# A change to a kernel

A Trainium2 kernel in Tile for eight cores. Each change is traced through the code before it is run; then its result is given, and at the end why.

## The inputs

From the reference program:

~~~python
kernel_name = 'mk_rec_standalone_d1_rec_r8_ec5f32'
_drawn_inputs = setup_float32
def setup_float32(seed: int=0):
    np.random.seed(seed)
    _w = jnp.asarray
    def _rec_inputs():
        import jax
        import jax.numpy as jnp
        _rk = jax.random.key(0)
        r_x0 = jax.random.bernoulli(jax.random.fold_in(_rk, 1), 1e-05, (1024, 12500)).astype(jnp.float32)
        r_x1 = jax.random.bernoulli(jax.random.fold_in(_rk, 2), 2e-05, (1024, 6250)).astype(jnp.float32)
        r_x2 = jax.random.bernoulli(jax.random.fold_in(_rk, 3), 5e-05, (1024, 2500)).astype(jnp.float32)
        r_x3 = jax.random.bernoulli(jax.random.fold_in(_rk, 4), 0.0001, (1024, 1250)).astype(jnp.float32)
        r_x4 = jax.random.bernoulli(jax.random.fold_in(_rk, 5), 0.0002, (1024, 625)).astype(jnp.float32)
        r_x5 = jax.random.bernoulli(jax.random.fold_in(_rk, 6), 0.0005, (1024, 250)).astype(jnp.float32)
        r_x6 = jax.random.bernoulli(jax.random.fold_in(_rk, 7), 0.001, (1024, 1000)).astype(jnp.float32)
        r_x7 = jax.random.bernoulli(jax.random.fold_in(_rk, 8), 0.002, (1024, 500)).astype(jnp.float32)
        r_x8 = jax.random.bernoulli(jax.random.fold_in(_rk, 9), 0.005, (1024, 200)).astype(jnp.float32)
        r_x9 = jax.random.bernoulli(jax.random.fold_in(_rk, 10), 0.01, (1024, 100)).astype(jnp.float32)
        return (r_x0, r_x1, r_x2, r_x3, r_x4, r_x5, r_x6, r_x7, r_x8, r_x9)
    r_x0, r_x1, r_x2, r_x3, r_x4, r_x5, r_x6, r_x7, r_x8, r_x9 = _rec_inputs()
    def _L0_rec_setup():
        import jax, jax.numpy as jnp
        import numpy as np
        VOCABS = [12500, 6250, 2500, 1250, 625, 250, 1000, 500, 200, 100]
        BATCH = 1024
        EMB_DIM = 64
        key = jax.random.key(0)
        inp = {}
        for i, v in enumerate(VOCABS):
            key, k_idx, k_w = jax.random.split(key, 3)
            idx = jax.random.randint(k_idx, (BATCH,), 0, v)
            inp[f'x{i}'] = jax.nn.one_hot(idx, v, dtype=jnp.float32)
            inp[f'w{i}'] = jax.random.normal(k_w, (v, EMB_DIM), dtype=jnp.float32) * 0.05
        return inp
    _L0_rec_all = _L0_rec_setup()
    _L0_rec_in = {k: v for k, v in _L0_rec_all.items() if k in ('w0', 'w1', 'w2', 'w3', 'w4', 'w5', 'w6', 'w7', 'w8', 'w9')}
    del _L0_rec_all
    return {'r_x0': r_x0, 'r_x1': r_x1, 'r_x2': r_x2, 'r_x3': r_x3, 'r_x4': r_x4, 'r_x5': r_x5, 'r_x6': r_x6, 'r_x7': r_x7, 'r_x8': r_x8, 'r_x9': r_x9, 'L0_rec_w0': _L0_rec_in['w0'], 'L0_rec_w1': _L0_rec_in['w1'], 'L0_rec_w2': _L0_rec_in['w2'], 'L0_rec_w3': _L0_rec_in['w3'], 'L0_rec_w4': _L0_rec_in['w4'], 'L0_rec_w5': _L0_rec_in['w5'], 'L0_rec_w6': _L0_rec_in['w6'], 'L0_rec_w7': _L0_rec_in['w7'], 'L0_rec_w8': _L0_rec_in['w8'], 'L0_rec_w9': _L0_rec_in['w9']}
def setup_float32(seed=0):
    import zlib
    import numpy as np
    out = dict(_drawn_inputs(seed))
    spreads = {}
    factors = {}
    for name, (base, spread) in spreads.items():
        noise = np.random.default_rng([zlib.crc32(name.encode()), seed]).standard_normal(out[name].shape)
        drawn = base * np.exp(spread * noise) if base else spread * noise
        out[name] = jnp.asarray(drawn.astype(out[name].dtype))
    for name, factor in factors.items():
        out[name] = (out[name] * factor).astype(out[name].dtype)
    return out
def setup_inputs():
    return {k: jnp.asarray(v).astype(jnp.bfloat16) for k, v in setup_float32(0).items()}
~~~

## The kernel

This version passes the check below.

~~~python
import numpy as np
from concourse import bass, mybir
from concourse.libnrt import PhysicalAddress, get_dma_mask_from_physical, logical_to_physical_core_id
BF = mybir.dt.bfloat16
F32 = mybir.dt.float32
U32 = mybir.dt.uint32
ET = mybir.EngineType
ACTF = mybir.ActivationFunctionType
ALU = mybir.AluOpType
V = [12500, 6250, 2500, 1250, 625, 250, 1000, 500, 200, 100]
NH = 8
XW = 896
NXT = 4
NPS = 3
END = 1000
def input_shard_spec():
    return {}
class Part:
    def __init__(self, table, off, g0, starts, width, lo=0, hi=None):
        self.t, self.off, self.g0, self.starts, self.width = table, off, g0, starts, width
        self.lo, self.hi = lo, hi
def plan(rank):
    if rank == 0:
        segs = [(0, 5), (320, 5)]
        parts = [(0, 0, 0, [9940 + 640 * g for g in range(4)], 640)]
    elif rank <= 5:
        segs = [(0, 4), (256, 4), (512, 5)]
        base, wd, t = {1: (0, 828, 0), 2: (3312, 828, 0), 3: (6624, 829, 0), 4: (0, 782, 1), 5: (3122, 782, 1)}[rank]
        parts = [(t, 0, 0, [base + wd * g for g in range(4)], wd)]
    elif rank == 6:
        segs = [(0, 5), (320, 5), (640, 4)]
        parts = [
            (2, 0, 0, [0, 620, 1240, 1860], 640),
            (7, 640, 0, [0, 248], 256),
            (8, 640, 2, [0], 256),
            (9, 640, 3, [0], 100),
        ]
    else:
        segs = [(0, 5), (320, 5), (640, 4)]
        parts = [
            (3, 0, 0, [0, 310, 620, 930], 320),
            (4, 320, 0, [0, 310], 320),
            (5, 320, 2, [0], 256),
            (6, 640, 0, [0, 248, 496, 744], 256),
        ]
    return segs, parts
SLOTS = {
    6: [(2, [(0, 0, 128), (1, 0, 128)]), (7, [(2, 0, 64)]), (8, [(2, 64, 32)]), (9, [(2, 96, 32)])],
    7: [(3, [(0, 0, 128)]), (4, [(1, 0, 64)]), (5, [(1, 64, 32)]), (6, [(2, 0, 128)])],
}
SENDS = {6: [(0, 1, 192), (1, 3, 512)], 7: [(0, 4, 256)]}
def x_loads(rank, h):
    segs, parts = plan(rank)
    out = []
    for t, off, g0, starts, wd in parts:
        stride = starts[1] - starts[0] if len(starts) > 1 else 0
        groups = [(g0, starts, wd)]
        if h == NH - 1 and starts[-1] + wd > V[t]:
            groups = [(g0, starts[:-1], wd)] if len(starts) > 1 else []
            groups.append((g0 + len(starts) - 1, starts[-1:], V[t] - starts[-1]))
        for gg, ss, ww in groups:
            mine = [i for i, (c, n) in enumerate(segs) if c < off + ww and off < c + 64 * n]
            cuts = [[i] for i in mine]
            if rank == 6 and 0 < h < NH - 1:
                cuts = [mine]
            for cut in cuts:
                a = max(off, segs[cut[0]][0])
                c, n = segs[cut[-1]]
                b = min(off + ww, c + 64 * n)
                out.append((cut, t, a, gg, len(ss), stride, ss[0] + a - off, b - a))
    return out
def x_pads(rank, h):
    segs, _ = plan(rank)
    width = segs[-1][0] + 64 * segs[-1][1]
    holes = []
    for g in range(4):
        cov = sorted((a, a + wd) for _, _, a, gg, ng, _, _, wd in x_loads(rank, h) if gg <= g < gg + ng)
        at = 0
        for a, b in cov + [(width, width)]:
            if a > at:
                holes.append([g, 1, at, a])
            at = max(at, b)
    if {(a, b) for _, _, a, b in holes} and all((0, 1) and sum(1 for q in holes if q[2:] == p[2:]) == 4 for p in holes):
        return [[0, 4, a, b] for a, b in sorted({(a, b) for _, _, a, b in holes})]
    return holes
def w_plan(rank):
    segs, parts = plan(rank)
    loads, zeroed = [], set()
    for t, off, g0, starts, wd in parts:
        for si, (c, n) in enumerate(segs):
            if not (c < off + wd and off < c + 64 * n):
                continue
            run, lo = 2 * n, c - off
            if len(starts) < 4:
                zeroed.add(si)
            todo = []
            for g, s in enumerate(starts):
                dup = max(0, min(starts[g - 1] + wd, V[t]) - s - lo) if g else 0
                rows = min(V[t] - s - lo, 32 * run)
                assert dup % run == 0
                if dup or rows < 32 * run:
                    zeroed.add(si)
                todo.append((dup // run, rows // run, rows % run))
            g = 0
            while g < len(starts):
                e = g
                while e < len(starts) and todo[e][:2] == todo[g][:2]:
                    e += 1
                r0, r1, _ = todo[g]
                d = starts[1] - starts[0] if len(starts) > 1 else 0
                if (r0, r1) == (0, 32):
                    loads.append((si, g0 + g, e - g, 0, 32, t, starts[g] + lo, d, run))
                elif r1 > r0:
                    for k in range(g, e):
                        loads.append((si, g0 + k, 1, r0, r1 - r0, t, starts[k] + lo + r0 * run, 0, run))
                for k in range(g, e):
                    if todo[k][2]:
                        loads.append((si, g0 + k, 1, r1, 1, t, starts[k] + lo + r1 * run, 0, todo[k][2]))
                g = e
    return loads, zeroed
def phys_of(logical, node):
    return PhysicalAddress.from_phys(logical_to_physical_core_id(logical, node, trn_type="TRN2"), node_id=node)
class Track:
    def __init__(self, engines, sems):
        self.e, self.s = engines, sems
        self.n = {k: 0 for k in engines}
        self.seen = {k: {} for k in engines}
        self.wr, self.rd = {}, {}
    def wait(self, eng, token, **kw):
        sem, val, name = token
        if self.seen[eng].get(name, 0) < val:
            self.e[eng].wait_ge(sem, val, **kw)
            self.seen[eng][name] = val
    def mark(self, key, token):
        self.wr.setdefault(key, []).append(token)
    def need(self, eng, reads, writes, strict=False):
        toks = []
        for k in reads:
            toks += self.wr.get(k, [])
        for k in writes:
            toks += [t for t in self.wr.get(k, []) + self.rd.get(k, []) if strict or t[2] != eng]
        best = {}
        for t in toks:
            if t[2] == eng == "pe":
                continue
            if t[1] > best.get(t[2], (None, 0, None))[1]:
                best[t[2]] = t
        for t in best.values():
            self.wait(eng, t)
    def op(self, eng, fn, reads=(), writes=(), more=False):
        self.need(eng, reads, writes)
        inst = fn()
        self.n[eng] += 1
        inst.then_inc(self.s[eng], 1)
        tok = (self.s[eng], self.n[eng], eng)
        for k in writes:
            if more:
                self.wr.setdefault(k, []).append(tok)
            else:
                self.wr[k] = [tok]
                self.rd[k] = []
        for k in reads:
            self.rd.setdefault(k, []).append(tok)
        return tok
    def close(self):
        for k, e in self.e.items():
            left = END - self.n[k]
            assert left > 0
            e.drain().then_inc(self.s[k], left)
def kernel(tc, ins, outs):
    nc = tc.nc
    xs = [ins[f"r_x{i}"] for i in range(10)]
    ws = [ins[f"L0_rec_w{i}"] for i in range(10)]
    out = outs[0]
    eye_dram = nc.inline_tensor(np.eye(128).astype(mybir.dt.np(BF)), name="eyes")
    def dram(t, offset, pattern):
        return bass.AP(t.tensor if hasattr(t, "tensor") else t, offset, pattern)
    import contextlib
    with contextlib.ExitStack() as st:
        pool = st.enter_context(tc.sbuf_pool(name="sb", bufs=1))
        pps = st.enter_context(tc.psum_pool(name="pps", bufs=1))
        x = [pool.tile([128, 4 * XW], BF, name=f"x{h}") for h in range(NH)]
        w = pool.tile([128, 14 * 128], BF, name="w")
        wm = pool.tile([128, 3 * 640], BF, name="wm")
        w2 = pool.tile([128, 14 * 128], BF, name="wsq")
        xt = [pool.tile([128, 14 * 128], F32, name=f"xt{i}") for i in range(NXT)]
        x2 = [pool.tile([128, 14 * 256], BF, name=f"xsq{i}") for i in range(NXT)]
        eye = pool.tile([128, 128], BF, name="eye")
        raw = [pool.tile([128, 384], BF, name=f"raw{b}") for b in range(NH)]
        stg = [pool.tile([128, 896], BF, name=f"stg{b}") for b in range(NH)]
        ot = [pool.tile([128, 704], BF, name=f"ot{b}") for b in range(NH)]
        tq = [pool.tile([128, 192], F32, name=f"tq{i}") for i in range(2)]
        ps = [pps.tile([128, 1024], F32, name=f"ps{i}") for i in range(NPS)]
        red = pps.tile([128, 1024], F32, name="red")
        E = {"sp": nc.sync, "act": nc.scalar, "pool": nc.gpsimd, "dve": nc.vector, "pe": nc.tensor}
        S = {k: tc.alloc_semaphore(f"s_{k}", fresh=True) for k in E}
        sx = {(h, s): tc.alloc_semaphore(f"sx{h}_{s}", fresh=True) for h in range(NH) for s in range(3)}
        sw = [tc.alloc_semaphore(f"sw{s}", fresh=True) for s in range(3)]
        swp = [tc.alloc_semaphore(f"swp{s}", fresh=True) for s in range(3)]
        se = tc.alloc_semaphore("se", fresh=True)
        ssend = tc.alloc_semaphore("ssend", fresh=True)
        srecv = [tc.alloc_semaphore(f"srecv{b}", fresh=True) for b in range(NH)]
        everything = [t[:] for t in [*x, w, wm, w2, *xt, *x2, eye, *raw, *stg, *tq, *ps, red]]
        done = {(S[k], END): list(everything) for k in E}
        with tc.tile_critical(name="all", done=done):
            for arm in nc.switch_core_id(engines=list(E.values()), n=256):
                rank = arm.logical % 8
                T = Track(E, S)
                segs, _ = plan(rank)
                ns = len(segs)
                j0s = [sum(n for _, n in segs[:i]) for i in range(ns)]
                slots = SLOTS.get(rank, [(None, [(i, 0, 128) for i in range(ns)])])
                nsl = len(slots)
                loads, zeroed = w_plan(rank)
                wcount = [[0, 0, 0], [0, 0, 0]]
                def wcols(si, rows):
                    a = j0s[si] * 128
                    return slice(a, a + rows * 64)
                for si in sorted(zeroed):
                    sl = wcols(si, 2 * segs[si][1])
                    T.op("pool", lambda: nc.gpsimd.memset(w[:, sl].bitcast(U32), 0), writes=[("w", si)])
                def load_w(l, eng):
                    si, g0, ng, r0, nr, t, row, d, rows = l
                    run = 2 * segs[si][1]
                    dst = w[32 * g0 + r0 : 32 * (g0 + ng - 1) + r0 + nr, wcols(si, rows)]
                    T.need(eng, [], [("w", si)] if si in zeroed else [], strict=True)
                    T.e[eng].dma_start(
                        out=dst,
                        in_=dram(ws[t], row * 64, [[d * 64, ng], [run * 64, nr], [1, rows * 64]]),
                    ).then_inc((swp if eng == "pool" else sw)[si], 16)
                    wcount[eng == "pool"][si] += 16
                split = (len(loads) + 1) // 2 if rank >= 6 else len(loads)
                for l in loads[:split]:
                    load_w(l, "act")
                ahead = 5
                def pad(h, eng):
                    for g, ng, a, b in x_pads(rank, h):
                        p0, np_ = 32 * g, 32 * ng
                        if a % 2:
                            v = x[h][:].rearrange("p (k c) -> p k c", k=4)[p0 : p0 + np_, :, a : a + 1]
                            T.op(eng, lambda: T.e[eng].memset(v, 0.0), writes=[("xp", h)], more=True)
                            a += 1
                        if b > a:
                            v = x[h][:].bitcast(U32).rearrange("p (k c) -> p k c", k=4)[p0 : p0 + np_, :, a // 2 : b // 2]
                            T.op(eng, lambda: T.e[eng].memset(v, 0), writes=[("xp", h)], more=True)
                order = []
                def load_x(h):
                    T.need("sp", [("xp", h)], [])
                    x3 = x[h][:].rearrange("p (k c) -> p k c", k=4)
                    loads_h = x_loads(rank, h)
                    for first in sorted({cut[0] for cut, *_ in loads_h}):
                        if len(order) >= ahead:
                            T.wait("sp", order[-ahead])
                        sem, name, n = sx[h, first], f"sx{h}_{first}", 0
                        for cut, t, a, g0, ng, d, c, wd in loads_h:
                            if cut[0] == first:
                                nc.sync.dma_start(
                                    out=x3[32 * g0 : 32 * (g0 + ng), :, a : a + wd],
                                    in_=dram(xs[t], h * 128 * V[t] + c, [[d, ng], [V[t], 128], [1, wd]]),
                                ).then_inc(sem, 16)
                                n += 16
                                segs_here = cut
                        order.append((sem, n, name))
                        for s in segs_here:
                            T.wr[("x", h, s)] = [order[-1]] + T.wr.get(("xp", h), [])
                pad(0, "dve")
                pad(1, "dve")
                if rank >= 6:
                    T.op("pool", lambda: nc.gpsimd.memset(wm[:].bitcast(U32), 0), writes=["wm"])
                    T.wait("pool", (S["pool"], T.n["pool"], "pool"))
                for h in range(NH):
                    if h > 1:
                        pad(h, "pool" if rank >= 6 and h % 2 == 0 else "dve")
                    load_x(h)
                    if h == 0:
                        for l in loads[split:]:
                            load_w(l, "pool")
                if rank >= 6:
                    T.wait("pool", (S["pool"], T.n["pool"], "pool"))
                if rank == 0:
                    nc.scalar.dma_start(out=eye[:], in_=eye_dram[:, :]).then_inc(se, 16)
                    T.wr["eye"] = [(se, 16, "se")]
                for si in range(ns):
                    T.wr[("w", si)] = [(sw[si], wcount[0][si], f"sw{si}"), (swp[si], wcount[1][si], f"swp{si}")]
                if rank == 5:
                    T.op("dve", lambda: nc.vector.memset(w[0:1, wcols(0, 6)], 0.0), writes=[("w", 0)], more=True)
                for si in range(ns):
                    sl = wcols(si, 2 * segs[si][1])
                    T.op("act", lambda: nc.scalar.activation(out=w2[:, sl], in_=w[:, sl], func=ACTF.Square), reads=[("w", si)], writes=[("w2", si)])
                masked = {}
                for i, (_, pieces) in enumerate(slots):
                    if pieces[0][2] < 128:
                        masked[i] = 640 * len(masked)
                def mask_weights():
                    for i, at in masked.items():
                        ((s, p0, np_),) = slots[i][1]
                        n = 128 * segs[s][1]
                        o = wm[p0 : p0 + np_, at : at + n]
                        T.op("dve", lambda: nc.vector.tensor_copy(out=o, in_=w[p0 : p0 + np_, wcols(s, 2 * segs[s][1])]), reads=[("w", s)], writes=["wm"], more=True)
                def transpose(h, s):
                    c, n = segs[s]
                    src = x[h][:].bitcast(F32).rearrange("p (k c) -> p k c", k=4)[:, :, c // 2 : c // 2 + 32 * n]
                    src = src.rearrange("p k (r j) -> p j k r", r=32)
                    dst = xt[h % NXT][:, j0s[s] * 128 : (j0s[s] + n) * 128]
                    T.op("dve", lambda: nc.vector.transpose(out=dst, in_=src), reads=[("x", h, s)], writes=[("xt", h % NXT, s)])
                def square(h, s, eng, a, b, part):
                    lo = j0s[s] * 256
                    o = x2[h % NXT][:, lo + a : lo + b]
                    i = xt[h % NXT][:].bitcast(BF)[:, lo + a : lo + b]
                    fn = {
                        "act": lambda: nc.scalar.activation(out=o, in_=i, func=ACTF.Square),
                        "dve": lambda: nc.vector.tensor_tensor(out=o, in0=i, in1=i, op=ALU.mult),
                        "pool": lambda: nc.gpsimd.tensor_tensor(out=o, in0=i, in1=i, op=ALU.mult),
                    }[eng]
                    T.op(eng, fn, reads=[("xt", h % NXT, s)], writes=[("x2", h % NXT, s, part)])
                def view(t, s):
                    return t.rearrange("p (j r two) -> p j r two", two=2, r=128)
                def products(h):
                    p = ps[h % NPS]
                    xv = view(xt[h % NXT][:].bitcast(BF), 0)
                    for i, (_, pieces) in enumerate(slots):
                        o = p[:, 512 - 64 * (nsl - i) : 512 - 64 * (nsl - i) + 64]
                        total = sum(2 * segs[s][1] for s, _, _ in pieces)
                        at = 0
                        for s, p0, np_ in pieces:
                            def go():
                                nonlocal at
                                for j in range(j0s[s], j0s[s] + segs[s][1]):
                                    for par in range(2):
                                        c = (j - j0s[s] if i in masked else j) * 128 + par * 64
                                        m = nc.tensor.matmul(
                                            o,
                                            lhsT=xv[:, j, :, par],
                                            rhs=wm[:, masked[i] + c : masked[i] + c + 64] if i in masked else w[:, c : c + 64],
                                            start=at == 0,
                                            stop=at == total - 1,
                                        )
                                        at += 1
                                return m
                            T.op("pe", go, reads=[("xt", h % NXT, s), "wm" if i in masked else ("w", s)], writes=[("ps", h % NPS)], more=at > 0 or i > 0)
                def squares(h, order):
                    p = ps[h % NPS]
                    xv = view(x2[h % NXT][:], 0)
                    total = sum(2 * n for _, n in segs)
                    at = 0
                    for s in order:
                        def go():
                            nonlocal at
                            for j in range(j0s[s], j0s[s] + segs[s][1]):
                                for par in range(2):
                                    m = nc.tensor.matmul(
                                        p[:, 512:576],
                                        lhsT=xv[:, j, :, par],
                                        rhs=w2[:, j * 128 + par * 64 : j * 128 + par * 64 + 64],
                                        start=at == 0,
                                        stop=at == total - 1,
                                    )
                                    at += 1
                            return m
                        T.op(
                            "pe", go,
                            reads=[("x2", h % NXT, s, q) for q in range(2)] + [("w2", s)],
                            writes=[("ps", h % NPS)], more=True,
                        )
                def finish_step(h):
                    n = 64 * (nsl + 1)
                    src = ps[h % NPS][:, 576 - n : 576]
                    if rank == 0:
                        T.op("act", lambda: nc.scalar.activation(out=stg[h][:, 0:128], in_=src, func=ACTF.Copy), reads=[("ps", h % NPS)], writes=[("stg", h)])
                    else:
                        T.op("act", lambda: nc.scalar.activation(out=raw[h][:, 0:n], in_=src, func=ACTF.Copy), reads=[("ps", h % NPS)], writes=[("raw", h)])
                root = phys_of(arm.logical - rank, arm.node_id_4)
                def mask_from(phys):
                    return get_dma_mask_from_physical(phys % 128, root.phys)
                def ndma(r):
                    return bin(mask_from(phys_of(arm.logical - rank + r, arm.node_id_4).phys)).count("1")
                nsent = 0
                def send(h):
                    nonlocal nsent
                    T.need("pool", [("raw", h)], [])
                    mask = mask_from(int(arm))
                    def go(o, i):
                        nonlocal nsent
                        nc.gpsimd.remote_dma(o, i, srecv[h], ssend, root.pnc, root.rid, mask)
                        nsent += bin(mask).count("1")
                    if rank < 6:
                        go(stg[h][:, rank * 128 : rank * 128 + 128], raw[h][:, 0:128])
                    else:
                        for s0, n, col in SENDS[rank]:
                            go(ot[h][:, col : col + 64 * n], raw[h][:, 64 * s0 : 64 * (s0 + n)])
                        q = 768 + 64 * (rank - 6)
                        go(stg[h][:, q : q + 64], raw[h][:, 64 * nsl : 64 * nsl + 64])
                def reduce_block(b):
                    t, sg, o = tq[b % 2], stg[b], ot[b]
                    T.need("pe", [("stg", b), "eye"], ["rT"])
                    total = sum(ndma(r) * (1 if r < 6 else 1 + len(SENDS[r])) for r in range(1, 8))
                    nc.tensor.wait_ge(srecv[b], total, synchronizes=[nc.tensor.lower_ap(sg[:]), nc.tensor.lower_ap(o[:])])
                    def acc(c0, srcs):
                        for i, (m, a, n) in enumerate(srcs):
                            r = nc.tensor.matmul(red[:, c0 + a : c0 + a + n], lhsT=eye[:], rhs=m, start=i == 0, stop=i == len(srcs) - 1)
                        return r
                    def sums():
                        acc(0, [(sg[:, 128 * r : 128 * r + 64], 0, 64) for r in range(6)] + [(o[:, 192 + 64 * i : 256 + 64 * i], 0, 64) for i in range(8)])
                        return acc(64, [(sg[:, 128 * r + 64 : 128 * r + 128], 0, 64) for r in range(6)] + [(sg[:, 768 + 64 * i : 832 + 64 * i], 0, 64) for i in range(2)])
                    def big():
                        acc(512, [(sg[:, 128 * r : 128 * r + 64], 0, 64) for r in range(4)])
                        return acc(576, [(sg[:, 128 * r : 128 * r + 64], 0, 64) for r in (4, 5)])
                    T.op("pe", sums, writes=["rT"])
                    T.op("pe", big, writes=["rE"])
                    T.op("dve", lambda: nc.vector.tensor_copy(out=t[:, 0:128], in_=red[:, 0:128]), reads=["rT"], writes=[("tq", b % 2)])
                    e = T.op("act", lambda: nc.scalar.activation(out=o[:, 64:192], in_=red[:, 512:640], func=ACTF.Copy), reads=["rE"], writes=[("oe", b)])
                    T.op("dve", lambda: nc.vector.scalar_tensor_tensor(
                        out=t[:, 128:192], in0=t[:, 0:64], scalar=0.5, in1=t[:, 0:64], op0=ALU.mult, op1=ALU.mult,
                    ), reads=[("tq", b % 2)], writes=[("tq2", b % 2)])
                    f = T.op("dve", lambda: nc.vector.scalar_tensor_tensor(
                        out=o[:, 0:64], in0=t[:, 64:128], scalar=-0.5, in1=t[:, 128:192], op0=ALU.mult, op1=ALU.add,
                    ), reads=[("tq2", b % 2)], writes=[("of", b)])
                    done[(S["act"], e[1])] = [ot[b][:]]
                    done[(S["dve"], f[1])] = [ot[b][:]]
                for h in range(NH):
                    last = h == NH - 1
                    cut = {0: 768, 6: 1024, 7: 1024}.get(rank, 768)
                    width = [256 * n for _, n in segs]
                    transpose(h, 0)
                    square(h, 0, "pool", 0, min(cut, width[0]), 0)
                    transpose(h, 1)
                    square(h, 0, "dve", cut, width[0], 1)
                    square(h, 1, "act", 0, width[1], 0)
                    if ns == 3:
                        transpose(h, 2)
                        if h == 0:
                            mask_weights()
                        half = width[2] // 2 if last else 0
                        if last:
                            square(h, 2, "dve", 0, half, 1)
                        square(h, 2, "act", half, width[2], 0)
                    if h:
                        finish_step(h - 1)
                        if rank:
                            send(h - 1)
                    products(h)
                    squares(h, [1, 0, 2][:ns] if ns == 3 else [1, 0])
                    if rank == 0 and h in (4, 6, 7):
                        reduce_block({4: 0, 6: 1, 7: 2}[h])
                finish_step(NH - 1)
                if rank:
                    send(NH - 1)
                    nc.gpsimd.wait_ge(ssend, nsent)
                else:
                    for b in range(3, NH):
                        reduce_block(b)
                T.close()
        for arm in tc.SwitchCoreId([ET.SP], n=256):
            if arm.logical % 8 == 0:
                for b in range(NH):
                    nc.sync.dma_start(
                        out=dram(out, 128 * b * 704, [[704, 4], [4 * 704, 32], [1, 704]]), in_=ot[b][:]
                    )
~~~

## The check

Each version is built for the chip and then run in the instruction-level simulator with its race detector on. The run must end, and the outputs must be finite and agree with the reference within bounds. A version can fail by a data race, a semaphore race, a deadlock, NaN or inf, wrong values, a read of memory that it has not written, or a refusal by the build. The simulator fills memory that was never written with NaN and refuses most reads of bytes that still belong to an earlier tile. Tile gives a tile its slot at its first write; tiles of one tag take their slots in the order in which the code first writes them, while other ready work may be reordered; a deadlock over slots is found when the kernel is built.

## Change 1, to the kernel above

~~~diff
--- before.py
+++ after.py
@@ -85,39 +85,32 @@
     return holes
 def w_plan(rank):
     segs, parts = plan(rank)
-    loads, zeroed = [], set()
+    loads, zeroed, masks = [], set(), {}
     for t, off, g0, starts, wd in parts:
         for si, (c, n) in enumerate(segs):
             if not (c < off + wd and off < c + 64 * n):
                 continue
             run, lo = 2 * n, c - off
-            if len(starts) < 4:
+            d = starts[1] - starts[0] if len(starts) > 1 else 0
+            full = [g for g, s in enumerate(starts) if s + lo + 32 * run <= V[t]]
+            if len(starts) < 4 or len(full) < len(starts):
                 zeroed.add(si)
-            todo = []
-            for g, s in enumerate(starts):
-                dup = max(0, min(starts[g - 1] + wd, V[t]) - s - lo) if g else 0
-                rows = min(V[t] - s - lo, 32 * run)
+            if full:
+                loads.append((si, 32 * g0, 32 * len(full), t, starts[0] + lo, d, len(full), run))
+            for g in range(len(full), len(starts)):
+                first = starts[g] + lo
+                rows = V[t] - first
+                p = 32 * (g0 + g)
+                if rows >= run:
+                    loads.append((si, p, rows // run, t, first, 0, 1, run))
+                if rows % run:
+                    loads.append((si, p + rows // run, 1, t, first + rows // run * run, 0, 1, rows % run))
+            for g in range(1, len(starts)):
+                dup = max(0, min(starts[g - 1] + wd, V[t]) - starts[g] - lo)
                 assert dup % run == 0
-                if dup or rows < 32 * run:
-                    zeroed.add(si)
-                todo.append((dup // run, rows // run, rows % run))
-            g = 0
-            while g < len(starts):
-                e = g
-                while e < len(starts) and todo[e][:2] == todo[g][:2]:
-                    e += 1
-                r0, r1, _ = todo[g]
-                d = starts[1] - starts[0] if len(starts) > 1 else 0
-                if (r0, r1) == (0, 32):
-                    loads.append((si, g0 + g, e - g, 0, 32, t, starts[g] + lo, d, run))
-                elif r1 > r0:
-                    for k in range(g, e):
-                        loads.append((si, g0 + k, 1, r0, r1 - r0, t, starts[k] + lo + r0 * run, 0, run))
-                for k in range(g, e):
-                    if todo[k][2]:
-                        loads.append((si, g0 + k, 1, r1, 1, t, starts[k] + lo + r1 * run, 0, todo[k][2]))
-                g = e
-    return loads, zeroed
+                if dup:
+                    masks.setdefault(si, []).append((32 * (g0 + g), dup // run))
+    return loads, zeroed, masks
 def phys_of(logical, node):
     return PhysicalAddress.from_phys(logical_to_physical_core_id(logical, node, trn_type="TRN2"), node_id=node)
 class Track:
@@ -182,6 +175,8 @@
         x = [pool.tile([128, 4 * XW], BF, name=f"x{h}") for h in range(NH)]
         w = pool.tile([128, 14 * 128], BF, name="w")
         wm = pool.tile([128, 3 * 640], BF, name="wm")
+        msk = pool.tile([128, 4], F32, name="msk")
+        dummy = pool.tile([128, 256], BF, name="dummy")
         w2 = pool.tile([128, 14 * 128], BF, name="wsq")
         xt = [pool.tile([128, 14 * 128], F32, name=f"xt{i}") for i in range(NXT)]
         x2 = [pool.tile([128, 14 * 256], BF, name=f"xsq{i}") for i in range(NXT)]
@@ -200,7 +195,7 @@
         se = tc.alloc_semaphore("se", fresh=True)
         ssend = tc.alloc_semaphore("ssend", fresh=True)
         srecv = [tc.alloc_semaphore(f"srecv{b}", fresh=True) for b in range(NH)]
-        everything = [t[:] for t in [*x, w, wm, w2, *xt, *x2, eye, *raw, *stg, *tq, *ps, red]]
+        everything = [t[:] for t in [*x, w, wm, msk, dummy, w2, *xt, *x2, eye, *raw, *stg, *tq, *ps, red]]
         done = {(S[k], END): list(everything) for k in E}
         with tc.tile_critical(name="all", done=done):
             for arm in nc.switch_core_id(engines=list(E.values()), n=256):
@@ -211,7 +206,7 @@
                 j0s = [sum(n for _, n in segs[:i]) for i in range(ns)]
                 slots = SLOTS.get(rank, [(None, [(i, 0, 128) for i in range(ns)])])
                 nsl = len(slots)
-                loads, zeroed = w_plan(rank)
+                loads, zeroed, masks = w_plan(rank)
                 wcount = [[0, 0, 0], [0, 0, 0]]
                 def wcols(si, rows):
                     a = j0s[si] * 128
@@ -220,16 +215,14 @@
                     sl = wcols(si, 2 * segs[si][1])
                     T.op("pool", lambda: nc.gpsimd.memset(w[:, sl].bitcast(U32), 0), writes=[("w", si)])
                 def load_w(l, eng):
-                    si, g0, ng, r0, nr, t, row, d, rows = l
-                    run = 2 * segs[si][1]
-                    dst = w[32 * g0 + r0 : 32 * (g0 + ng - 1) + r0 + nr, wcols(si, rows)]
+                    si, p0, np_, t, row, d, ng, rows = l
                     T.need(eng, [], [("w", si)] if si in zeroed else [], strict=True)
                     T.e[eng].dma_start(
-                        out=dst,
-                        in_=dram(ws[t], row * 64, [[d * 64, ng], [run * 64, nr], [1, rows * 64]]),
+                        out=w[p0 : p0 + np_, wcols(si, rows)],
+                        in_=dram(ws[t], row * 64, [[d * 64, ng], [rows * 64, np_ // ng], [1, rows * 64]]),
                     ).then_inc((swp if eng == "pool" else sw)[si], 16)
                     wcount[eng == "pool"][si] += 16
-                split = (len(loads) + 1) // 2 if rank >= 6 else len(loads)
+                split = (len(loads) + 2) // 2 if rank >= 6 else len(loads)
                 for l in loads[:split]:
                     load_w(l, "act")
                 ahead = 5
@@ -263,8 +256,20 @@
                         order.append((sem, n, name))
                         for s in segs_here:
                             T.wr[("x", h, s)] = [order[-1]] + T.wr.get(("xp", h), [])
+                T.op("dve", lambda: nc.vector.memset(dummy[:].bitcast(U32), 0), writes=["dummy"])
+                def warm():
+                    for i in range(15):
+                        m = nc.tensor.matmul(red[:, 0:256], lhsT=dummy[:, 0:128], rhs=dummy[:], start=True, stop=True)
+                    return m
+                T.op("pe", warm, reads=["dummy"], writes=["rT"])
                 pad(0, "dve")
                 pad(1, "dve")
+                if masks:
+                    T.op("dve", lambda: nc.vector.memset(msk[:], 1.0), writes=["msk"])
+                    T.need("dve", ["msk"], [])
+                    for si, drops in masks.items():
+                        for p0, np_ in drops:
+                            T.op("dve", lambda: nc.vector.memset(msk[p0 : p0 + np_, si : si + 1], 0.0), writes=["msk"], more=True)
                 if rank >= 6:
                     T.op("pool", lambda: nc.gpsimd.memset(wm[:].bitcast(U32), 0), writes=["wm"])
                     T.wait("pool", (S["pool"], T.n["pool"], "pool"))
@@ -286,17 +291,28 @@
                     T.op("dve", lambda: nc.vector.memset(w[0:1, wcols(0, 6)], 0.0), writes=[("w", 0)], more=True)
                 for si in range(ns):
                     sl = wcols(si, 2 * segs[si][1])
-                    T.op("act", lambda: nc.scalar.activation(out=w2[:, sl], in_=w[:, sl], func=ACTF.Square), reads=[("w", si)], writes=[("w2", si)])
+                    m = dict(scale=msk[:, si : si + 1]) if si in masks else {}
+                    T.op("act", lambda: nc.scalar.activation(out=w2[:, sl], in_=w[:, sl], func=ACTF.Square, **m), reads=[("w", si), "msk"], writes=[("w2", si)])
+                def mask_mul(o, si, p0, np_):
+                    i = w[p0 : p0 + np_, wcols(si, 2 * segs[si][1])]
+                    if si in masks:
+                        return nc.vector.tensor_scalar(out=o, in0=i, scalar1=msk[p0 : p0 + np_, si : si + 1], scalar2=None, op0=ALU.mult)
+                    return nc.vector.tensor_copy(out=o, in_=i)
                 masked = {}
                 for i, (_, pieces) in enumerate(slots):
                     if pieces[0][2] < 128:
                         masked[i] = 640 * len(masked)
-                def mask_weights():
+                shared = {slots[i][1][0][0] for i in masked}
+                def mask_weights(s):
+                    if s in masks and s not in shared:
+                        T.op("dve", lambda: mask_mul(w[:, wcols(s, 2 * segs[s][1])], s, 0, 128), reads=[("w2", s), "msk"], writes=[("w", s)], more=True)
                     for i, at in masked.items():
-                        ((s, p0, np_),) = slots[i][1]
+                        if slots[i][1][0][0] != s:
+                            continue
+                        ((_, p0, np_),) = slots[i][1]
                         n = 128 * segs[s][1]
                         o = wm[p0 : p0 + np_, at : at + n]
-                        T.op("dve", lambda: nc.vector.tensor_copy(out=o, in_=w[p0 : p0 + np_, wcols(s, 2 * segs[s][1])]), reads=[("w", s)], writes=["wm"], more=True)
+                        T.op("dve", lambda: mask_mul(o, s, p0, np_), reads=[("w", s), "msk"], writes=["wm"], more=True)
                 def transpose(h, s):
                     c, n = segs[s]
                     src = x[h][:].bitcast(F32).rearrange("p (k c) -> p k c", k=4)[:, :, c // 2 : c // 2 + 32 * n]
@@ -315,16 +331,18 @@
                     T.op(eng, fn, reads=[("xt", h % NXT, s)], writes=[("x2", h % NXT, s, part)])
                 def view(t, s):
                     return t.rearrange("p (j r two) -> p j r two", two=2, r=128)
-                def products(h):
+                started = {}
+                def products(h, which):
                     p = ps[h % NPS]
                     xv = view(xt[h % NXT][:].bitcast(BF), 0)
-                    for i, (_, pieces) in enumerate(slots):
-                        o = p[:, 512 - 64 * (nsl - i) : 512 - 64 * (nsl - i) + 64]
-                        total = sum(2 * segs[s][1] for s, _, _ in pieces)
-                        at = 0
-                        for s, p0, np_ in pieces:
+                    for s in which:
+                        for i, (_, pieces) in enumerate(slots):
+                            if s not in [q[0] for q in pieces]:
+                                continue
+                            o = p[:, 512 - 64 * (nsl - i) : 512 - 64 * (nsl - i) + 64]
+                            total = sum(2 * segs[q][1] for q, _, _ in pieces)
                             def go():
-                                nonlocal at
+                                at = started.get((h, i), 0)
                                 for j in range(j0s[s], j0s[s] + segs[s][1]):
                                     for par in range(2):
                                         c = (j - j0s[s] if i in masked else j) * 128 + par * 64
@@ -336,8 +354,12 @@
                                             stop=at == total - 1,
                                         )
                                         at += 1
+                                started[h, i] = at
                                 return m
-                            T.op("pe", go, reads=[("xt", h % NXT, s), "wm" if i in masked else ("w", s)], writes=[("ps", h % NPS)], more=at > 0 or i > 0)
+                            T.op(
+                                "pe", go, reads=[("xt", h % NXT, s), "wm" if i in masked else ("w", s)],
+                                writes=[("ps", h % NPS)], more=any(k[0] == h for k in started),
+                            )
                 def squares(h, order):
                     p = ps[h % NPS]
                     xv = view(x2[h % NXT][:], 0)
@@ -421,27 +443,32 @@
                     last = h == NH - 1
                     cut = {0: 768, 6: 1024, 7: 1024}.get(rank, 768)
                     width = [256 * n for _, n in segs]
-                    transpose(h, 0)
+                    def prepare(s):
+                        transpose(h, s)
+                        if h == 0:
+                            mask_weights(s)
+                    prepare(0)
                     square(h, 0, "pool", 0, min(cut, width[0]), 0)
-                    transpose(h, 1)
+                    prepare(1)
                     square(h, 0, "dve", cut, width[0], 1)
                     square(h, 1, "act", 0, width[1], 0)
+                    products(h, [0, 1] if ns == 3 else [0])
+                    if h:
+                        squares(h - 1, [1, 0, 2][:ns] if ns == 3 else [1, 0])
                     if ns == 3:
-                        transpose(h, 2)
-                        if h == 0:
-                            mask_weights()
+                        prepare(2)
                         half = width[2] // 2 if last else 0
                         if last:
                             square(h, 2, "dve", 0, half, 1)
                         square(h, 2, "act", half, width[2], 0)
+                    products(h, [ns - 1])
                     if h:
                         finish_step(h - 1)
                         if rank:
                             send(h - 1)
-                    products(h)
-                    squares(h, [1, 0, 2][:ns] if ns == 3 else [1, 0])
-                    if rank == 0 and h in (4, 6, 7):
-                        reduce_block({4: 0, 6: 1, 7: 2}[h])
+                    if rank == 0 and h in (5, 6, 7):
+                        reduce_block(h - 5)
+                squares(NH - 1, [1, 0, 2] if ns == 3 else [1, 0])
                 finish_step(NH - 1)
                 if rank:
                     send(NH - 1)
~~~

### Trace

1. The hunks in order.
 - `w_plan` rewritten: duplicated rows are loaded, and returned as `masks`.
 - New tiles `msk` [128,4] F32 and `dummy` [128,256] BF, both added to `everything`.
 - `load_w` takes a flat partition start and count; `split` uses `+ 2`.
 - `dummy` memset, 15 warm matmuls into `red[:, 0:256]` (key "rT"), and `msk` memsets on DVE.
 - The w2 Square takes `scale=msk` column; `mask_mul`; `mask_weights(s)` may now rewrite `w` in place.
 - `products(h, which)` split by segment, with counters in `started`.
 - The main loop delays `squares` one step; `reduce_block(h - 5)` at h 5, 6, 7; a trailing `squares(NH - 1)`.

2. Does the new plan fill every weight row that is read?
 - Rank 0: starts 9940 to 11860; the last is 11860+320+320 = 12500, so all four groups are full in both segments.
 - Rank 3: 9111+832 = 9943, full.
 - Rank 5, segment 2: 5468+512 = 5980 and 5980+320 = 6300 > 6250, so three groups are full; group 3 has 270 rows, 27 partitions from 96, remainder 0. Segment 2 is in `zeroed`, so partitions 123 to 127 are zero.
 - Rank 6: table 2 is full in both segments (1860+640 = 2500). Table 7: group 0 is full, group 1 has 252 rows: 31 partitions at 32, and 4 rows at partition 63 from row 496. Table 8 has 25 partitions at 64. Table 9 has 12 at 96 and 4 rows at 108. Segment 2 is zeroed.
 - Rank 7: table 3 full; table 4 group 1 has 315 rows: 31 partitions and 5 rows at 63; table 5 has 25 at 64; table 6 full (744+256 = 1000). Segment 1 is zeroed.
 Segments outside `zeroed` have all 128 partitions and all columns loaded. No two loads overlap.

3. Source pattern: `[[d * 64, ng], [rows * 64, np_ // ng], [1, rows * 64]]`. With full groups, `rows` equals `run` and `np_ // ng` is 32. A remainder has `np_` 1, so its middle step is unused. Same bytes as before, plus the duplicates.

4. Are duplicates counted twice? Rank 6, table 2, segment 0: dup is 640-620 = 20, run 10, so masks of 2 partitions at 32, 64, 96; segment 1 has lo 320, so dup 0. Table 7: 256-248 = 8, run 8, one partition at 32. Rank 7: segment 0 one partition at 32, 64, 96; segment 1 one at 32; segment 2 one at 32, 64, 96. Every `dup % run` is 0. Ranks 0 to 5 give 0 throughout. The masked partitions are the first of group g, and their rows are in the last of group g-1, so one copy survives.

5. Who writes `msk` first? `memset(msk[:], 1.0)`, then `T.need("dve", ["msk"], [])` waits for that token before the small memsets. Their tokens append, and a reader takes the highest DVE count. The Trainium skill's vector page warns that the pipeline drain does not protect a same-engine read-after-write; here, between two writes, the semaphore wait is explicit. Ranks without masks never read `msk`, and `T.wr.get` yields an empty list.

6. In-place multiply of `w`: can it outrun the ACT Square, or can PE read unmasked rows? `T.op("dve", ..., reads=[("w2", s), "msk"], writes=[("w", s)], more=True)`. The write side collects the DMA tokens `sw` and `swp` and the ACT read token in `rd`; the read side names ACT's w2 token too. Hence DVE starts after DMA and Square. Its token is appended to `("w", s)`. `products(0, [0, 1])` comes after `prepare(0)` and `prepare(1)`, and `products(0, [2])` after `prepare(2)`, so PE waits for it. Closed by the DVE token on that key.

7. Masked slots: rank 6 has `shared` = {2}, rank 7 has {1}, so those go to `wm` through `mask_mul(o, s, p0, np_)` at partitions 0, 64, 96. "wm" carries the Pool memset token, which DVE waits on, and PE reads "wm". `w2` is scaled by the same column, and 0 and 1 survive squaring.

8. Legality: `tensor_scalar` takes one SBUF tensor and an F32 [P,1] scalar starting on the same partition; ACTIVATE accepts a per-partition scale, as the Trainium skill's ScalarE page states. The warm matmul has K 128, M 128, N 256 in one bank, and `dummy` is zeroed by DVE first, with "dummy" as a read.

9. Does warm leave trouble in `red`? Its last writer is PE under "rT"; rank 0's later `sums` begins with `start=True` on PE, and matmuls complete in issue order. Nobody reads the warm values. It lies in bank 0 of `red`, before any other engine touches that tile.

10. Accumulation groups in bank 0 of `ps[h % NPS]`. Rank 6: s=0 sends 10 matmuls to slot 0 (start at 0), s=1 continues at 10 and stops at 19, then s=2 runs slots 1, 2, 3 whole. Rank 7: slot 0 whole; slots 1 and 2 whole; slot 3 whole. Ranks 1 to 5: counts 0-7, 8-15, then 16-25 after `squares(h - 1)`. Does that insertion clear the open group's bits? `squares(h - 1)` writes columns 512:576 of another tile, so another bank; the PSUM page limits the clear to one bank and its quadrants. Sums stay intact.

11. `more=any(k[0] == h for k in started)` is evaluated before `go`: False for the first op of h, resetting the key after `need` has waited on the ACT read of step h-3. For h=3 that is `finish_step(0)`, issued during h=1. Each later op appends.

12. Does `finish_step(h - 1)` cover the delayed squares? For h=1 the order is products(1,[0,1]), squares(0), products(1,[2]), finish_step(0). Its read of `("ps", 0)` takes the largest PE token, which is squares(0). PE meanwhile writes ps1, in other banks. The last is squares(7) followed by finish_step(7).

13. `x2` slots: squares(h-4) is issued in iteration h-3, so `square(h, ...)` finds its PE reader in `rd` and waits. At h=4, slot 0 was last read by squares(0) during h=1. `xt` likewise has its products and squares recorded earlier.

14. A cycle? PE at h=1 waits on x2 of step 0, whose ACT and DVE work precedes anything waiting on PE. DVE's mask op waits on ACT's w2, which waits on DMA and the early `msk` memsets. At rank 0, reduce_block(0) at h=5 waits for sends of step 0, which other ranks issue without rank 0; stg 0, 1, 2 are filled by h=1, 2, 3. No loop is found.

15. Space: the declared growth is 528 bytes a partition, with the total near 160 KB; PSUM stays 3·2+2 = 8 banks. Op counts stay far below END.

16. Weighing: no fault survived. The riskiest new access is the in-place DVE rewrite of `w` between ACT's Square and PE's products, closed by `reads=[("w2", s), "msk"], writes=[("w", s)]`. The forecast is a pass, with the remaining doubt on builder checks not shown.

Verdict before the run: it passes the check (chance of passing: 87 in 100).

### Result

The version passed the check.

## Why change 1 passed

A near version failed with a data race:

~~~text
concourse.bass_interp.WorkerRaceCondition: Worker process crashed during simulation: 7 (exit code 1), 8 (exit code 1)
Worker 7 raised bass_rust.RaceCondition: Single-core race (core 6)
WRITE(msk_110) without proper synchronization with prior op WRITE(msk_110) which is DVE instruction #4, but this WRITE is only synchronized with DVE instructions through #0.
Prior Instruction I-186 : DVE Memset out=[dt.float32@msk_110_set:[[4, 128], [1, 4]]] mode=Const constant=1065353216  update:S[s_dve]++1 layer=timed_kernel
Current Instruction I-187 : DVE Memset out=[dt.float32@msk_110_set+128:[[4, 2], [1, 1]]] mode=Const constant=0  update:S[s_dve]++1 layer=timed_kernel
Prior Instruction Traceback:
[cut]
~~~

From that version to this one:

~~~diff
--- before.py
+++ after.py
@@ -267,4 +267,5 @@
                 if masks:
                     T.op("dve", lambda: nc.vector.memset(msk[:], 1.0), writes=["msk"])
+                    T.need("dve", ["msk"], [])
                     for si, drops in masks.items():
                         for p0, np_ in drops:
~~~

The easiest place to break was the `msk` setup. DVE writes 1.0 to the whole tile, then writes zeros into small parts of it. `T.op` gives no order between those writes. For written keys, `need` keeps only tokens with `strict or t[2] != eng`, so DVE's own earlier write is dropped. The line that keeps it right is `T.need("dve", ["msk"], [])`. It passes the key as a read, and a read's same-engine token is dropped only for `"pe"`, so DVE waits for its first memset.

The near version lacks only that line. Its message names the pair: I-186, the memset of 128 partitions by 4 columns (constant 1065353216, which is 1.0), and I-187, a zero memset at element 128. With 4 elements a row that is partition 32, column 0, over 2 partitions: rank 6's first drop for table 2, and the message says core 6. The prior write is DVE #4, while DVE had synchronized only through #0.

The small memsets touch disjoint partitions or columns, so they need no order among themselves. The deciding rule is the message's: a later DVE write over bytes that an earlier DVE write filled must be synchronized with that write. The vector page measures only same-engine read-after-write, so what the near version would do on a chip is not shown here.

The in-place rewrite of `w` is kept by `reads=[("w2", s), "msk"]` and `writes=[("w", s)]`.

The trace in hindsight. The forecast was right. Step 5 decided the place that the near version shows to be fragile: it quoted the `T.need` line and said it waits before the small memsets. It did not spell out why `T.op` alone would not wait, which is the `t[2] != eng` filter. Step 16 ranked the in-place rewrite of `w` as the riskiest access instead; its closing line in step 6 holds. Step 15's declared space recounts to 159,760 bytes with 528 added. The pass settles, for the simulator, the builder doubt left in step 16 and the no-cycle finding of step 14; no step rested on left-out lines.

To carry over. When a change fills a tile and then overwrites parts of it on the same engine, other than PE, through a tracker like this one, check whether the tracker drops same-engine write tokens, and find the explicit wait or drain between the two writes.
